# A change to a kernel

A Trainium2 kernel in raw Bass. Each change is traced through the code before it is run; then its result is given, and at the end why.

## The inputs

From the reference program:

~~~python
kernel_name = 'mk_gnn_preln_d1_gnn_r8_f48694'
_drawn_inputs = setup_inputs
def setup_inputs(seed: int=0):
    np.random.seed(seed)
    _w = jnp.asarray
    def _rec_inputs():
        import jax
        import jax.numpy as jnp
        _gk = jax.random.key(seed)
        x = -0.0003713 + 1 * jax.random.normal(jax.random.fold_in(_gk, 1), (12500, 128), jnp.float32)
        src = jax.random.randint(jax.random.fold_in(_gk, 2), (200000,), 0, 12500, jnp.int32)
        dst = jax.random.randint(jax.random.fold_in(_gk, 3), (200000,), 0, 12500, jnp.int32)
        _o = jnp.argsort(dst, stable=True)
        src = src[_o]
        dst = dst[_o]
        edge_attr_48 = -4.21973e-05 + 0.999841 * jax.random.normal(jax.random.fold_in(_gk, 11), (200000, 48), jnp.float32)
        return (x, src, dst, edge_attr_48)
    x, src, dst, edge_attr_48 = _rec_inputs()
    def _L0_gnn_setup():
        import jax, jax.numpy as jnp
        import numpy as np
        N_NODES = 12500
        N_EDGES = 200000
        NODE_DIM = 128
        EDGE_DIM = 48
        HID = 256
        OUT_DIM = 128
        IN_DIM = NODE_DIM + EDGE_DIM
        key = jax.random.key(seed)
        ks = jax.random.split(key, 10)
        def glorot(k, fan_in, fan_out):
            s = (6.0 / (fan_in + fan_out)) ** 0.5
            return jax.random.uniform(k, (fan_in, fan_out), jnp.float32, -s, s)
        return {'x': jax.random.normal(ks[0], (N_NODES, NODE_DIM), jnp.float32), 'edge_attr': jax.random.normal(ks[1], (N_EDGES, EDGE_DIM), jnp.float32), 'edge_index': jax.random.randint(ks[2], (2, N_EDGES), 0, N_NODES, jnp.int64), 'W1': glorot(ks[3], IN_DIM, HID), 'b1': jnp.zeros((HID,), jnp.float32), 'W2': glorot(ks[4], HID, HID), 'b2': jnp.zeros((HID,), jnp.float32), 'W3': glorot(ks[5], HID, OUT_DIM), 'b3': jnp.zeros((OUT_DIM,), jnp.float32)}
    _L0_gnn_all = _L0_gnn_setup()
    _L0_gnn_in = {k: v for k, v in _L0_gnn_all.items() if k in ('W1', 'b1', 'W2', 'b2', 'W3', 'b3')}
    del _L0_gnn_all
    return {'x': x, 'src': src, 'dst': dst, 'edge_attr_48': edge_attr_48, 'L0_gnn_W1': _L0_gnn_in['W1'], 'L0_gnn_b1': _L0_gnn_in['b1'], 'L0_gnn_W2': _L0_gnn_in['W2'], 'L0_gnn_b2': _L0_gnn_in['b2'], 'L0_gnn_W3': _L0_gnn_in['W3'], 'L0_gnn_b3': _L0_gnn_in['b3']}
def setup_inputs(seed=0):
    import zlib
    import numpy as np
    out = dict(_drawn_inputs(seed))
    spreads = {'L0_gnn_b1': (0.0, 0.273), 'L0_gnn_b2': (0.0, 0.1), 'L0_gnn_b3': (0.0, 0.1)}
    factors = {}
    for name, (base, spread) in spreads.items():
        noise = np.random.default_rng([zlib.crc32(name.encode()), seed]).standard_normal(out[name].shape)
        drawn = base * np.exp(spread * noise) if base else spread * noise
        out[name] = jnp.asarray(drawn.astype(out[name].dtype))
    for name, factor in factors.items():
        out[name] = (out[name] * factor).astype(out[name].dtype)
    return out
~~~

## The kernel

This version passes the check below. Parts that the changes do not touch are left out, as marked.

~~~python
from contextlib import ExitStack
import concourse.bass as bass
from concourse import mybir
ALU = mybir.AluOpType
ACT = mybir.ActivationFunctionType
AX = mybir.AxisListType
F32 = mybir.dt.float32
F32R = mybir.dt.float32r
I32 = mybir.dt.int32
def gnn_kernel(nc, x, dst, edge_attr, W1, b1, W2, b2, W3, b3, out):
    N, D = x.shape
    E, ED = edge_attr.shape
    HID = W1.shape[1]
    P = 128
    M = HID // P
    EPS = 1e-5
    PER = 4
    GROUP = P * PER
    NG = -(-E // GROUP)
    TAIL_P = (E - (NG - 1) * GROUP) // PER
    NPG = GROUP * N // E
    GPT = 14
    HALF = GPT // 2
    TILE = NPG * GPT
    TP = TILE // PER
    NT = -(-N // TILE)
    LAST_P = (N - (NT - 1) * TILE) // PER
    BANK = 512
    OVER = BANK - TILE
    WINDOW = 42
    REACH = (WINDOW - 1) / 2
    EARLY = 3
    SLACK = EARLY * NPG
    ROWS = 4
    FULL_ROWS = NG // P
    LAST_G = NG - FULL_ROWS * P
    FAR = float(1 << 20)
# ... lines 38 to 47 stand in the diff
        n = min(HALF, NG - g0)
        return n, min(n, NG - 1 - g0)
    def nodes_p(t):
        return LAST_P if isinstance(t, int) and t == NT - 1 else TP
    with ExitStack() as ctx:
        def sb(name, shape, dt=F32):
            return ctx.enter_context(nc.sbuf_tensor(name, shape, dt))
        def ps(name, shape, dt=F32):
            return ctx.enter_context(nc.psum_tensor(name, shape, dt))
        def sem(name):
            return ctx.enter_context(nc.semaphore(name))
        w1x_hi = sb("w1x_hi", [D, HID], F32R)
        w1x_lo = sb("w1x_lo", [D, HID], F32R)
        w1e_hi = sb("w1e_hi", [ROW2 + ED, HID], F32R)
        w1e_lo = sb("w1e_lo", [ROW2 + ED, HID], F32R)
        w2_hi = sb("w2_hi", [P, M, HID], F32R)
        w2_lo = sb("w2_lo", [P, M, HID], F32R)
# ... lines 65 to 68 left out
        zeros = sb("zeros", [P, 1])
        silu_try = sb("silu_try", [P, 1])
        ident = sb("ident", [P, P])
# ... lines 72 to 79 left out
        first_i = sb("first_i", [P, ROWS], I32)
        g = {n: sb("g_" + n, [P, ROWS]) for n in (
            "base", "middle", "minus_middle", "centre", "tilet", "tile", "tile_half", "pair", "parity",
# ... lines 83 to 85 left out
        rel = sb("rel", [P, NG, PER])
        offset_row = sb("offset_row", [1, ROWS * P], I32)
# ... lines 88 to 96 stand in the diff
        stats = sb("stats", [P, PER, 6])
        meanvar = sb("meanvar", [P, 2, PER, 2])
# ... lines 99 to 103 left out
        hT_hi = sb("hT_hi", [D, TILE], F32R)
        hT_lo = sb("hT_lo", [D, TILE], F32R)
        agg = sb("agg", [ED, TILE])
        agg_hilo = sb("agg_hilo", [ROW2 + ED, TILE], F32R)
        h = sb("h", [P, 2 * M, TILE])
        h1, h2 = h[:, 0:M], h[:, M:2 * M]
        h1_hi = sb("h1_hi", [P, M, TILE], F32R)
        h1_lo = sb("h1_lo", [P, M, TILE], F32R)
# ... lines 112 to 114 left out
        w2_in = load_w[:, 0:M * HID].rearrange("p (m n) -> p m n", m=M)
        w1x_in = load_w[:, M * HID:(M + 1) * HID]
        w1e_in = load_w[0:ROW2 + ED, (M + 1) * HID:(M + 2) * HID]
        gen_rel = h[:, :, :].rearrange("p m n -> p (m n)")[:, 0:NG * PER].rearrange(
            "p (g j) -> p g j", j=PER)
        tile_cols = xn[:, 1].rearrange("p q d -> p (q d)")[:, 0:TILE]
        tile_i = resid[:, 1].rearrange("p q d -> p (q d)")[:, 0:TILE].bitcast(I32)
        gen_raw = resid[:, 0].rearrange("p q d -> p (q d)")[:, 0:PER * ED].rearrange("p (j d) -> p j d", j=PER)
# ... lines 123 to 133 stand in the diff
        s_dst0 = sem("first_dst_rows_loaded")
        s_dst = sem("dst_loaded")
        s_pool_const = sem("pool_const")
        s_pool_zero = sem("pool_zero")
        s_idx = sem("index_step")
        s_small0 = sem("first_offsets_placed")
# ... lines 140 to 142 left out
        s_smallT = sem("small_transposed")
        s_off = sem("offsets_ready")
        s_relrow = sem("rel_rows_ready")
        s_relT = sem("rel_transposed")
        s_rel = sem("rel_ready")
# ... lines 148 to 153 left out
        s_carry0 = sem("carry_zeroed")
        s_carry0_act = sem("carry_zeroed_by_act")
# ... lines 156 to 162 stand in the diff
        s_agg_hi = sem("agg_hi_ready")
        s_agg_lo = sem("agg_lo_ready")
# ... lines 165 to 168 left out
        s_stats = sem("stats_ready")
# ... lines 170 to 180 left out
        s_h1 = sem("h1_ready")
        s_h1_hi = sem("h1_hi_ready")
        s_h1_lo = sem("h1_lo_ready")
        s_z2 = sem("z2_ready")
        s_h2 = sem("h2_ready")
# ... lines 186 to 189 left out
        def wait(eng, s, count):
            if isinstance(count, int) and count <= 0:
                return
            eng.wait_ge(s, count)
# ... lines 194 to 208 left out
        def has(i, lag, count):
            return not isinstance(i, int) or 0 <= i - lag < count
        def slot_turn(i, parity):
            return (i - parity) // 2 + 1
        @block.sync
        def _(sp):
            rows = dst[0:FULL_ROWS * P * GROUP].rearrange("(c r e) -> r c e", r=P, e=GROUP)
# ... lines 216 to 218 left out
            def load_edges(i, parity, half):
                n, full = groups_of(i, half)
                slot = 2 * parity + half
                wait(sp, s_summed, 2 * (i - 2) + half + 1)
                e0 = (i * GPT + half * HALF) * GROUP
                sp.dma_start(raw[:, slot, 0:full].rearrange("p g j d -> p g (j d)"),
                             edge_attr[bass.ds(e0, full * GROUP), :].rearrange(
                                 "(g p j) d -> p g (j d)", p=P, j=PER)).then_inc(s_edges[slot], 16)
                if full < n:
                    sp.dma_start(raw[0:TAIL_P, slot, full].rearrange("p j d -> p (j d)"),
                                 edge_attr[E - TAIL_P * PER:E, :].rearrange(
                                     "(p j) d -> p (j d)", j=PER)).then_inc(s_edges[slot], 16)
            def load_x(t, parity):
                wait(sp, s_plain, t - 1)
# ... lines 233 to 242 left out
            sp.dma_start(first_i[:, 0:FULL_ROWS], rows[:, :, 0], allow_slow_non_contiguous=True).then_inc(s_first, 16)
            sp.dma_start(dst_rows[:, 0, :], rows[:, 0, :]).then_inc(s_dst0, 16)
# ... lines 245 to 249 left out
            sp.dma_start(dst_rows[:, 1:FULL_ROWS, :], rows[:, 1:FULL_ROWS, :]).then_inc(s_dst, 16)
            sp.dma_start(dst_rows[0:LAST_G - 1, FULL_ROWS, :], last_rows).then_inc(s_dst, 16)
# ... lines 252 to 257 left out
            load_edges(1, 1, 0)
            sp.dma_start(w2_in, W2.rearrange("(m p) n -> p m n", p=P)).then_inc(s_weights, 16)
            sp.dma_start(w1x_in, W1[0:D, :]).then_inc(s_weights, 16)
            for a in (0, ROW2):
                sp.dma_start(w1e_in[a:a + ED, :], W1[D:D + ED, :]).then_inc(s_weights, 16)
            load_edges(1, 1, 1)
            sp.dma_start(b1c[:, :], b1.rearrange("(m p) -> p m", p=P), allow_slow_non_contiguous=True).then_inc(s_const, 16)
            sp.dma_start(b2c[:, :], b2.rearrange("(m p) -> p m", p=P), allow_slow_non_contiguous=True).then_inc(s_const, 16)
# ... lines 266 to 273 stand in the diff
                                 edge_attr[bass.ds(gr * GROUP, rows * PER), :].rearrange(
                                     "(p j) d -> p (j d)", j=PER)).then_inc(s_gen_raw, 16)
# ... lines 276 to 278 left out
                    load(gr, P)
                sp.wait_ge(s_gen_sum, (NG - 1) * NT)
# ... lines 281 to 292 stand in the diff
            sp.wait_ge(s_stored[0], 16 * (NT // 2))
            sp.wait_ge(s_stored[1], 16 * (NT // 2 + 1))
        WEIGHTS, CONSTS = 16 * 4, 16 * 4
        @block.gpsimd
        def _(pool):
            pool.iota(window_i[:, :], pattern=[[1, WINDOW]], base=0, channel_multiplier=0).then_inc(s_pool_const, 1)
            pool.iota(centre_i[:, :], pattern=[[NPG * P, ROWS]], base=0,
                      channel_multiplier=NPG).then_inc(s_pool_const, 1)
            pool.memset(zeros[:, :], 0.0).then_inc(s_pool_const, 1)
            pool.memset(ones, 1.0).then_inc(s_pool_const, 1)
            pool.wait_ge(s_pool_const, 4)
            pool.affine_select(out=ident[:, :], in_=ones, compare_op=ALU.is_equal, fill=0.0, base=0,
# ... lines 305 to 316 stand in the diff
                pool.wait_ge(s_eps, i + 1)
                wait(pool, s_xn, i - 1)
                wait(pool, s_nmr, i - 1)
                pool.tensor_tensor(rstd[0:np_, parity], vareps[0:np_, :], minus_half[0:np_, :],
                                   ALU.pow).then_inc(s_rstd, 1)
            def step(i, parity):
                if has(i, 0, NT):
# ... lines 324 to 329 stand in the diff
            def clear_bank(k):
                act.activation(agg_ps[0:ED, k, :], zeros[0:ED, :].broadcast_to([ED, BANK]),
                               ACT.Copy).then_inc(s_clear, 1)
            act.wait_ge(s_pool_const, 3)
            act.activation(silu_try[:, :], zeros[:, :], ACT.Silu)
            def clear_carry(k):
                a, b = ACT_ZEROS[k:k + 2]
                act.activation(agg_carry[:, a:b], zeros[0:ED, :].broadcast_to([ED, b - a]),
                               ACT.Copy).then_inc(s_carry0_act, 1)
# ... lines 339 to 353 stand in the diff
            act.activation(w2_hi[:, :, :].rearrange("p m n -> p (m n)"), w2_in.rearrange("p m n -> p (m n)"),
                           ACT.Copy).then_inc(s_w_hi, 1)
            act.activation(w1x_hi[:, :], w1x_in, ACT.Copy).then_inc(s_w_hi, 1)
            act.wait_ge(s_pool_zero, 3)
            for a in (0, ROW2):
                act.activation(w1e_hi[a:a + ED, :], w1e_in[a:a + ED, :], ACT.Copy).then_inc(s_w_hi, 1)
            def normalize(i, parity):
                np_ = nodes_p(i)
                act.wait_ge(s_x[parity], 16 * slot_turn(i, parity) + (16 if np_ != TP else 0))
                act.wait_ge(s_nmr, i + 1)
                wait(act, s_tp, i - 1)
                wait(act, s_plain, i - 1)
                for q in range(PER):
                    ln = act.activation(xn[0:np_, parity, q, :], x_t[0:np_, parity, q, :], ACT.Identity,
                                        bias=nmr[0:np_, parity, q:q + 1], scale=rstd[0:np_, parity, q:q + 1])
                ln.then_inc(s_xn, 1)
            def relu(t):
                n = PER * nodes_p(t)
                act.wait_ge(s_tp, t + 1)
                wait(act, s_z1, M * t)
                act.activation(hT_hi[:, 0:n], tp[:, 0:n], ACT.Relu).then_inc(s_hT, 1)
            def split_agg(t):
                n = PER * nodes_p(t)
                act.wait_ge(s_agg, t + 1)
                wait(act, s_z1, M * t)
                act.activation(agg_hilo[0:ED, 0:n], agg[:, 0:n], ACT.Copy).then_inc(s_agg_hi, 1)
            def activate2(t):
                n = PER * nodes_p(t)
# ... lines 382 to 395 stand in the diff
                    act.activation(h1_hi[:, m, 0:n], h1[:, m, 0:n], ACT.Copy).then_inc(s_h1_hi, 1)
            def step(i, parity):
# ... lines 398 to 415 stand in the diff
        def _(dve):
            links = [0]
# ... lines 418 to 422 left out
            link(*[dve.memset(tile[:, :], 0) for tile in (g["base"], farthest)])
            dve.wait_ge(s_pool_const, 2)
# ... lines 425 to 431 left out
            link(dve.tensor_scalar(g["pair"][:, :], g["tile_half"][:, :], MAGIC, -MAGIC, ALU.add, ALU.add),
                 dve.tensor_tensor(g["in_tile"][:, :], g["centre"][:, :], g["begin"][:, :], ALU.subtract))
            link(dve.scalar_tensor_tensor(g["parity"][:, :], g["pair"][:, :], -2.0, g["tile"][:, :],
                                          ALU.mult, ALU.add))
# ... lines 436 to 443 left out
            link(*[dve.tensor_copy(g["base"][0:r, c], first_i[0:r, c]) for r, c in row_sets])
# ... lines 445 to 456 left out
                 dve.scalar_tensor_tensor(g["before"][:, :], g["place"][:, :], 0.0, g["if_before"][:, :],
                                          ALU.is_lt, ALU.mult),
# ... lines 459 to 470 left out
            dve.scalar_tensor_tensor(g["placed"][:, 0:1], g["moved3"][:, 0:1], g["valid"][:, 0:1],
                                     g["at_centre"][:, 0:1], ALU.mult, ALU.add).then_inc(s_small0, 1)
# ... lines 473 to 475 left out
            def load_stats(i, parity):
                np_ = nodes_p(i)
                dve.wait_ge(s_x[parity], 16 * slot_turn(i, parity) + (16 if np_ != TP else 0))
                wait(dve, s_eps, i)
                wait(dve, s_nmr, i - 1)
                for q in range(PER):
                    st = dve.bn_stats(stats[0:np_, q, :], x_t[0:np_, parity, q, :])
                st.then_inc(s_stats, 1)
            def aggregate_stats(i, parity):
                np_ = nodes_p(i)
                for q in range(PER):
                    mv = dve.bn_aggr(meanvar[0:np_, parity, q, :], stats[0:np_, q, :])
                mv.then_inc(s_mv, 1)
                dve.wait_ge(s_mv, i + 1)
                wait(dve, s_rstd, i)
                dve.tensor_scalar(vareps[0:np_, :], meanvar[0:np_, parity, :, 1], EPS, None,
                                  ALU.add).then_inc(s_eps, 1)
            def shift_of_norm(i, parity):
                np_ = nodes_p(i)
                dve.wait_ge(s_rstd, i + 1)
                wait(dve, s_xn, i - 1)
                dve.scalar_tensor_tensor(nmr[0:np_, parity], meanvar[0:np_, parity, :, 0], -1.0,
                                         rstd[0:np_, parity], ALU.mult, ALU.mult).then_inc(s_nmr, 1)
            def onehot_of(i, parity, half):
                n, _ = groups_of(i, half)
                slot = 2 * parity + half
                cols = rel[:, :, :].rearrange("p g j -> p (g j)")[
# ... lines 503 to 506 left out
            def make_onehot(i, parity, half):
                wait(dve, s_summed, 2 * (i - 2) + half + 1)
                onehot_of(i, parity, half).then_inc(s_onehot, 1)
            def weights_lo():
                dve.wait_ge(s_w_hi, 4)
                dve.wait_ge(s_pool_zero, 4)
                for lo, whole, hi in (
                        (w2_lo[:, :, :].rearrange("p m n -> p (m n)"), w2_in.rearrange("p m n -> p (m n)"),
                         w2_hi[:, :, :].rearrange("p m n -> p (m n)")),
                        (w1x_lo[:, :], w1x_in, w1x_hi[:, :]),
                        (w1e_lo[0:ED, :], w1e_in[0:ED, :], w1e_hi[0:ED, :])):
                    dve.tensor_tensor(lo, whole, hi.bitcast(F32), ALU.subtract).then_inc(s_w_lo, 1)
            dve.wait_ge(s_small0T, 1)
            dve.tensor_copy(offset_row[:, 0:P], z3[0:1, 0, :]).then_inc(s_off0, 1)
            dve.wait_ge(s_rel, 1)
            make_onehot(0, 0, 0)
            make_onehot(0, 0, 1)
# ... lines 524 to 548 stand in the diff
                    chain[0] += 1
                    ins.then_inc(s_gen_chain, 1)
                    dve.wait_ge(s_gen_chain, chain[0])
                def turn(rounds, into, shift, sign):
                    for c in range(ROWS):
                        r = P if c < FULL_ROWS else LAST_G
                        dve.tensor_scalar(rel_rows[0:r, c, :], dst_rows[0:r, c, :], shift[0:r, c:c + 1], None,
                                          sign).then_inc(s_gen_rows, 1)
                    dve.wait_ge(s_gen_relT, ROWS * (rounds + 1))
# ... lines 558 to 564 stand in the diff
                step_of(dve.scalar_tensor_tensor(g["shift"][:, :], g["invalid"][:, :], FAR, g["middle"][:, :],
                                                 ALU.mult, ALU.add))
                dve.wait_ge(s_pool_zero, 4)
                step_of(dve.tensor_copy(tile_cols, tile_i))
# ... lines 569 to 577 stand in the diff
                        "p g j -> p (g j)")).then_inc(s_gen_chain, 1)
                    with dve.Fori(0, NT) as n:
# ... lines 580 to 589 left out
                        dve.tensor_scalar(gen_cols[:, :], gen_cols[:, :], -float(TILE), None,
                                          ALU.add).then_inc(s_gen_chain, 1)
                    dve.wait_ge(s_gen_chain, gr * (2 * NT + 1) + 2 * NT + 1 + before)
                with dve.Fori(0, NG) as gr:
                    group(gr)
            where_invalid(dve, mybir.EngineType.DVE, general_path)
# ... lines 596 to 602 stand in the diff
                dve.wait_ge(s_carry0_act, len(ACT_ZEROS) - 1)
                wait(dve, s_carried, t)
                wait(dve, s_agg_lo, t)
                dve.tensor_tensor(agg[:, 0:n], agg_ps[0:ED, parity, 0:n],
                                  agg_carry[:, bass.ds(t * TILE, n)], ALU.add).then_inc(s_agg, 1)
                if has(t, 0, NT - 1):
                    over = agg_carry[:, bass.ds((t + 1) * TILE, OVER)]
                    dve.tensor_tensor(over, agg_ps[0:ED, parity, TILE:BANK], over,
                                      ALU.add).then_inc(s_carried, 1)
            def agg_lo(t):
                n = PER * nodes_p(t)
                dve.wait_ge(s_agg_hi, t + 1)
                dve.tensor_tensor(agg_hilo[ROW2:ROW2 + ED, 0:n], agg[:, 0:n], agg_hilo[0:ED, 0:n].bitcast(F32),
                                  ALU.subtract).then_inc(s_agg_lo, 1)
            def relu_lo(t):
                n = PER * nodes_p(t)
                dve.wait_ge(s_hT, t + 1)
                wait(dve, s_z1, M * t)
                dve.scalar_tensor_tensor(hT_lo[:, 0:n], tp[:, 0:n], 0.0, hT_hi[:, 0:n].bitcast(F32),
                                         ALU.max, ALU.subtract).then_inc(s_hT_lo, 1)
            def h1_lo_part(t, m):
                n = PER * nodes_p(t)
                dve.wait_ge(s_h1_hi, M * t + m + 1)
                wait(dve, s_z2, M * t)
                dve.tensor_tensor(h1_lo[:, m, 0:n], h1[:, m, 0:n], h1_hi[:, m, 0:n].bitcast(F32),
                                  ALU.subtract).then_inc(s_h1_lo, 1)
            def add_x(t, parity):
                np_ = nodes_p(t)
                dve.wait_ge(s_xn, t + 1)
                wait(dve, s_out, t - 1)
# ... lines 633 to 636 left out
            def add_b3(t, parity):
# ... lines 638 to 641 left out
                dve.tensor_tensor(resid[0:np_, parity], resid[0:np_, parity],
                                  b3r[0:np_, :].unsqueeze(1).broadcast_to([np_, PER, D]),
                                  ALU.add).then_inc(s_resid, 1)
            def finish(t, parity):
# ... lines 646 to 648 left out
                wait(dve, s_stored[parity], 16 * (slot_turn(t, parity) - 1))
# ... lines 650 to 679 stand in the diff
        @block.tensor
        def _(pe):
            pe.wait_ge(s_pool_const, 6)
            n_groups = [P] * FULL_ROWS + [LAST_G]
            def turn_rows(c):
# ... lines 685 to 691 stand in the diff
            for _ in range(WARM0):
                pe.matmul(tp[:, 0:P], ident[:, :], ident[:, :], start=True, stop=True)
            pe.wait_ge(s_small0, 1)
# ... lines 695 to 711 stand in the diff
                def group(gr, rows):
                    with pe.Fori(0, NT) as n:
                        pe.wait_ge(s_gen_raw, (gr + 1) * 16)
                        pe.wait_ge(s_gen_onehot, gr * NT + n + 1)
                        for j in range(PER):
                            mm = pe.matmul(z3[0:ED, :, :].rearrange("p q d -> p (q d)")[:, 0:TILE],
                                           gen_raw[0:rows, j, :], gen_onehot[0:rows, j, :],
                                           start=(j == 0), stop=(j == PER - 1))
                        mm.then_inc(s_gen_sum, 1)
# ... lines 721 to 759 stand in the diff
                wait(pe, s_hT_lo, t)
                for q in range(PER):
                    tr = pe.transpose(tp[:, q * np_:(q + 1) * np_], xn[0:np_, parity, q, :],
                                      ident[0:np_, 0:np_])
                tr.then_inc(s_tp, 1)
# ... lines 765 to 771 stand in the diff
                    pe.wait_ge(s_weights, WEIGHTS)
# ... lines 773 to 801 stand in the diff
                np_ = nodes_p(t)
                wait(pe, s_out, t)
                pe.wait_ge(s_h2, M * t + M)
                for q in range(PER):
                    for k in range(M):
                        mm = pe.matmul(z3[0:np_, q, :], h2[:, k, q * np_:(q + 1) * np_],
                                       w3[:, k, :], start=(k == 0), stop=(k == M - 1))
                mm.then_inc(s_z3, 1)
            def step(i, parity):
                if has(i, 1, NT):
# ... lines 812 to 845 stand in the diff
    import numpy as _np
# ... lines 847 to 859 left out
~~~

## The check

Each version is built for the chip and then run in the instruction-level simulator with its race detector on. The run must end, and the outputs must be finite and agree with the reference within bounds. A version can fail by a data race, a semaphore race, a deadlock, NaN or inf, wrong values, a read of memory that it has not written, or a refusal by the build. The simulator fills memory that was never written with NaN and refuses most reads of bytes that still belong to an earlier tile.

## Change 1, to the kernel above

~~~diff
--- before.py
+++ after.py
@@ -38,10 +38,11 @@
     ROW2 = 64
     MAGIC = 1.5 * 2.0 ** 23
     assert N * GROUP == NPG * E and E % PER == 0 and N % PER == 0
-    assert (2 * HALF - EARLY) * PER * WINDOW >= PER * TILE
+    PAIRS = GPT // 2
+    STAGED = PAIRS * WINDOW
     assert WINDOW <= OVER and FULL_ROWS == ROWS - 1
-    LOOP_FIRST, LOOP_END = 4, 24
-    WARM0, WARM1, WARM2 = 10, 6, 4
+    LOOP_FIRST, LOOP_END = 4, 22
+    WARM0, WARM1 = 10, 6
     STEPS = NT + 2
     def groups_of(i, half):
         g0 = i * GPT + half * HALF if isinstance(i, int) else 0
@@ -88,9 +89,10 @@
         any_invalid = sb("any_invalid", [1, 1], I32)
         raw = sb("raw", [P, 4, HALF, PER, ED])
         onehot = sb("onehot", [P, 4, HALF * PER, WINDOW])
+        staged = sb("staged", [ROW2 + ED, 2, PAIRS, WINDOW])
         agg_carry = sb("agg_carry", [ED, NT * TILE + OVER])
-        POOL_ZEROS = 5 * TILE
-        ACT_ZEROS = (POOL_ZEROS, 10 * TILE, 15 * TILE, 21 * TILE, NT * TILE + OVER)
+        POOL_ZEROS = 2 * TILE
+        ACT_ZEROS = (POOL_ZEROS, 14 * TILE, 25 * TILE, NT * TILE + OVER)
         gen_onehot = onehot[:, 2:4].rearrange("p s e w -> p (s e w)")[:, 0:PER * TILE].rearrange(
             "p (j n) -> p j n", j=PER)
         x_t = sb("x_t", [P, 2, PER, D])
@@ -123,11 +125,15 @@
         gen_cols = sb("gen_cols", [P, PER])
         agg_ps = ps("agg_ps", [P, 2, BANK])
         tp = ps("tp", [P, BANK])
-        z1 = ps("z1", [P, M, BANK])
-        z2 = ps("z2", [P, M, BANK])
+        stage = ps("stage", [P, BANK])
+        z = ps("z", [P, M, BANK])
         z3 = ps("z3", [P, PER, D])
-        row_banks = (z1[:, 0, :], z1[:, 1, :], z2[:, 0, :], z2[:, 1, :])
-        invalid_sum = z2[0:1, 1, 500:502]
+        SPARE = 304
+        row_banks = (z[:, 0, :], z[:, 1, :], z3[:, :, :].rearrange("p q d -> p (q d)"),
+                     stage[:, SPARE:SPARE + PER * LAST_G])
+        invalid_sum = stage[0:1, 500:502]
+        def rows_turned(c):
+            return row_banks[c].rearrange("p (j r) -> p j r", j=PER)[:, :, 0:P if c < FULL_ROWS else LAST_G]
         s_weights = sem("weights_loaded")
         s_const = sem("const_loaded")
         s_first = sem("first_dst_loaded")
@@ -156,7 +162,9 @@
         s_edges = [sem(f"edges_loaded{k}") for k in range(4)]
         s_onehot = sem("onehot_ready")
         s_summed = sem("half_summed")
-        s_summed_part = sem("part_of_half_summed")
+        s_stage_clear = sem("stage_clear")
+        s_staged = sem("sums_staged")
+        s_placed = sem("batch_placed")
         s_closed = sem("bank_closed")
         s_clear = sem("bank_clear")
         s_agg = sem("agg_ready")
@@ -266,8 +274,9 @@
             sp.dma_start(b3r[:, :], b3.rearrange("(r n) -> r n", r=1).broadcast_to([P, D])).then_inc(s_const, 16)
             sp.dma_start(w3[:, :, :], W3.rearrange("(m p) n -> p m n", p=P)).then_inc(s_const, 16)
             load_x(1, 1)
-            for half in range(2):
-                load_edges(2, 0, half)
+            for t in (2, 3):
+                for half in range(2):
+                    load_edges(t, t % 2, half)
             def general_loads():
                 def load(gr, rows):
                     sp.dma_start(gen_raw[0:rows].rearrange("p j d -> p (j d)"),
@@ -281,12 +290,12 @@
                 load(NG - 1, TAIL_P)
             where_invalid(sp, mybir.EngineType.SP, general_loads)
             def step(i, parity):
-                if has(i, -2, NT):
-                    load_edges(i + 2, parity, 0)
+                if has(i, -3, NT):
+                    load_edges(i + 3, 1 - parity, 0)
                 if has(i, -1, NT):
                     load_x(i + 1, 1 - parity)
-                if has(i, -2, NT):
-                    load_edges(i + 2, parity, 1)
+                if has(i, -3, NT):
+                    load_edges(i + 3, 1 - parity, 1)
                 if has(i, 2, NT):
                     store(i - 2, parity)
             pipeline(sp, step)
@@ -305,12 +314,9 @@
                                pattern=[[-1, P]], channel_multiplier=1).then_inc(s_pool_const, 1)
             pool.memset(one[:, :], 1.0).then_inc(s_pool_const, 1)
             pool.memset(minus_half[:, :], -0.5).then_inc(s_pool_const, 1)
-            pool.wait_ge(s_pool_const, 5)
-            pool.wait_ge(s_small0, 1)
             pool.memset(agg_hilo[:, :].bitcast(F32), 0.0).then_inc(s_pool_zero, 1)
             pool.memset(w1e_hi[:, :].bitcast(F32), 0.0).then_inc(s_pool_zero, 1)
             pool.memset(w1e_lo[:, :].bitcast(F32), 0.0).then_inc(s_pool_zero, 1)
-            pool.iota(tile_i[:, :], pattern=[[1, TILE]], base=0, channel_multiplier=0).then_inc(s_pool_zero, 1)
             pool.memset(agg_carry[:, 0:POOL_ZEROS], 0.0).then_inc(s_carry0, 1)
             def rstd_of(i, parity):
                 np_ = nodes_p(i)
@@ -324,6 +330,7 @@
                     rstd_of(i, parity)
             pool.wait_ge(s_pool_const, 7)
             rstd_of(0, 0)
+            pool.iota(tile_i[:, :], pattern=[[1, TILE]], base=0, channel_multiplier=0).then_inc(s_pool_zero, 1)
             pipeline(pool, step)
         @block.scalar
         def _(act):
@@ -339,15 +346,20 @@
             def rel_of(c):
                 n = P if c < FULL_ROWS else LAST_G
                 act.wait_ge(s_relT, c + 1)
-                act.activation(rel[:, c * P:c * P + n, :],
-                               row_banks[c].rearrange("p (j r) -> p r j", j=PER)[:, 0:n, :],
+                act.activation(rel[:, c * P:c * P + n, :], rows_turned(c).rearrange("p j r -> p r j"),
                                ACT.Copy).then_inc(s_rel, 1)
+            def stage_sums(t, parity):
+                act.wait_ge(s_summed, 2 * t + 2)
+                wait(act, s_placed, t)
+                act.activation(staged[:, parity].rearrange("d k w -> d (k w)"), stage[0:ROW2 + ED, 0:STAGED],
+                               ACT.Copy).then_inc(s_staged, 1)
+            act.activation(stage[:, :], zeros[:, :].broadcast_to([P, BANK]), ACT.Copy).then_inc(s_stage_clear, 1)
             for k in range(2):
                 clear_bank(k)
             clear_carry(0)
             rel_of(0)
+            stage_sums(0, 0)
             clear_carry(1)
-            clear_carry(2)
             for c in range(1, ROWS):
                 rel_of(c)
             act.wait_ge(s_weights, WEIGHTS)
@@ -382,14 +394,14 @@
                 for m in range(M):
                     act.wait_ge(s_z2, M * t + m + 1)
                     wait(act, s_z3, t)
-                    act.activation(h2[:, m, 0:n], z2[:, m, 0:n], ACT.Silu,
+                    act.activation(h2[:, m, 0:n], z[:, m, 0:n], ACT.Silu,
                                    bias=b2c[:, m:m + 1]).then_inc(s_h2, 1)
             def activate1(t):
                 n = PER * nodes_p(t)
                 for m in range(M):
                     act.wait_ge(s_z1, M * t + m + 1)
                     wait(act, s_h1_lo, M * (t - 1) + m + 1)
-                    act.activation(h1[:, m, 0:n], z1[:, m, 0:n], ACT.Silu,
+                    act.activation(h1[:, m, 0:n], z[:, m, 0:n], ACT.Silu,
                                    bias=b1c[:, m:m + 1]).then_inc(s_h1, 1)
                     act.wait_ge(s_h1, M * t + m + 1)
                     wait(act, s_z2, M * t)
@@ -398,18 +410,21 @@
                 if has(i, 1, NT):
                     relu(i - 1)
                 if isinstance(i, int) and i == 1:
-                    clear_carry(3)
+                    clear_carry(2)
+                if has(i, 1, NT):
+                    split_agg(i - 1)
                 if has(i, 1, NT - 2):
                     act.wait_ge(s_carried, i)
                     clear_bank(1 - parity)
-                if has(i, 1, NT):
-                    split_agg(i - 1)
-                if has(i, 0, NT):
-                    normalize(i, parity)
                 if has(i, 2, NT):
                     activate2(i - 2)
                 if has(i, 1, NT):
                     activate1(i - 1)
+                if has(i, 0, NT):
+                    normalize(i, parity)
+                if has(i, -1, NT):
+                    stage_sums(i + 1, 1 - parity)
+            stage_sums(1, 1)
             normalize(0, 0)
             pipeline(act, step)
         @block.vector
@@ -524,25 +539,27 @@
             dve.wait_ge(s_dst, 64)
             for c in range(1, ROWS):
                 rows_of(c)
-            make_onehot(1, 1, 0)
-            load_stats(0, 0)
-            dve.wait_ge(s_stats, 1)
-            aggregate_stats(0, 0)
-            make_onehot(1, 1, 1)
             dve.wait_ge(s_relrow, ROWS)
             link(reduce_of(P, slice(1, FULL_ROWS)), reduce_of(LAST_G, slice(FULL_ROWS, ROWS)))
-            shift_of_norm(0, 0)
             link(dve.scalar_tensor_tensor(g["valid"][:, 1:ROWS], farthest[:, 1:ROWS], REACH, g["ok3"][:, 1:ROWS],
                                           ALU.is_le, ALU.mult))
             link(dve.tensor_tensor(g["chosen"][:, 1:ROWS], g["moved3"][:, 1:ROWS], g["valid"][:, 1:ROWS], ALU.mult),
                  dve.tensor_scalar(g["invalid"][:, :], g["valid"][:, :], -1.0, 1.0, ALU.mult, ALU.add))
             dve.tensor_tensor(g["placed"][:, 1:ROWS], g["chosen"][:, 1:ROWS], g["at_centre"][:, 1:ROWS],
                               ALU.add).then_inc(s_small, 1)
-            weights_lo()
+            make_onehot(1, 1, 0)
+            load_stats(0, 0)
+            dve.wait_ge(s_stats, 1)
+            aggregate_stats(0, 0)
+            make_onehot(1, 1, 1)
+            shift_of_norm(0, 0)
             dve.wait_ge(s_smallT, 1)
             dve.tensor_copy(offset_row[:, P:], z3[0:1, 1:ROWS, :].rearrange("p q d -> p (q d)"))
             dve.tensor_reduce(any_invalid[:, :], invalid_sum, AX.X, ALU.max).then_inc(s_off, 1)
+            weights_lo()
             dve.wait_ge(s_rel, ROWS)
+            for half in range(2):
+                make_onehot(2, 0, half)
             def general_path():
                 chain = [0]
                 def step_of(ins):
@@ -558,7 +575,7 @@
                     for c in range(ROWS):
                         r = P if c < FULL_ROWS else LAST_G
                         ins = dve.tensor_copy(into[:, c * P:c * P + r, :],
-                                              row_banks[c].rearrange("p (j r) -> p r j", j=PER)[:, 0:r, :])
+                                              rows_turned(c).rearrange("p j r -> p r j"))
                     step_of(ins)
                 dve.wait_ge(s_relT, ROWS)
                 step_of(dve.tensor_scalar(g["ok1"][:, :], g["valid"][:, :], FAR, None, ALU.mult))
@@ -569,9 +586,9 @@
                 dve.wait_ge(s_carry0, 1)
                 dve.wait_ge(s_carry0_act, len(ACT_ZEROS) - 1)
                 turn(0, gen_rel, g["ok1"], ALU.add)
-                dve.wait_ge(s_onehot, 4)
+                dve.wait_ge(s_onehot, 6)
                 turn(1, rel, g["shift"], ALU.subtract)
-                dve.wait_ge(s_summed_part, 1)
+                dve.wait_ge(s_summed, 4)
                 before = chain[0]
                 def group(gr):
                     dve.tensor_copy(gen_cols[:, :], gen_rel[:, bass.ds(gr, 1), :].rearrange(
@@ -596,7 +613,7 @@
             def carry_over(t, parity):
                 n = PER * nodes_p(t)
                 if isinstance(t, int) and t == NT - 1:
-                    dve.wait_ge(s_summed, 2 * NT)
+                    dve.wait_ge(s_placed, NT)
                 else:
                     dve.wait_ge(s_closed, t + 1)
                 dve.wait_ge(s_carry0, 1)
@@ -650,30 +667,28 @@
                 dve.tensor_tensor(out_t[0:np_, parity], z3[0:np_, :, :], resid[0:np_, parity],
                                   ALU.add).then_inc(s_out, 1)
             def step(i, parity):
-                if has(i, 2, NT):
-                    h1_lo_part(i - 2, 0)
+                if has(i, 1, NT):
+                    relu_lo(i - 1)
+                    carry_over(i - 1, 1 - parity)
                 if has(i, 0, NT):
                     load_stats(i, parity)
+                    dve.wait_ge(s_stats, i + 1)
                 if has(i, 1, NT):
-                    carry_over(i - 1, 1 - parity)
-                if has(i, 0, NT):
-                    dve.wait_ge(s_stats, i + 1)
-                if has(i, 2, NT):
-                    h1_lo_part(i - 2, 1)
+                    agg_lo(i - 1)
                 if has(i, 0, NT):
                     aggregate_stats(i, parity)
-                if has(i, 1, NT):
-                    relu_lo(i - 1)
-                    agg_lo(i - 1)
+                if has(i, -2, NT):
+                    make_onehot(i + 2, parity, 0)
                 if has(i, 0, NT):
                     shift_of_norm(i, parity)
-                if has(i, -1, NT):
-                    make_onehot(i + 1, 1 - parity, 0)
                 if has(i, 1, NT):
+                    h1_lo_part(i - 1, 0)
                     add_x(i - 1, 1 - parity)
+                    h1_lo_part(i - 1, 1)
+                if has(i, -2, NT):
+                    make_onehot(i + 2, parity, 1)
+                if has(i, 1, NT):
                     add_b3(i - 1, 1 - parity)
-                if has(i, -1, NT):
-                    make_onehot(i + 1, 1 - parity, 1)
                 if has(i, 2, NT):
                     finish(i - 2, parity)
             pipeline(dve, step)
@@ -685,7 +700,7 @@
                 r = n_groups[c]
                 pe.wait_ge(s_relrow, c + 1)
                 for j in range(PER):
-                    tr = pe.transpose(row_banks[c][:, j * P:j * P + r],
+                    tr = pe.transpose(rows_turned(c)[:, j, :],
                                       rel_rows[0:r, c, :].rearrange("r (p j) -> r j p", j=PER)[:, j, :],
                                       ident[0:r, 0:r])
                 tr.then_inc(s_relT, 1)
@@ -695,17 +710,13 @@
             pe.matmul(z3[0:1, 0, :], g["placed"][:, 0:1], ident[:, :], start=True, stop=True).then_inc(s_small0T, 1)
             turn_rows(0)
             for k in range(WARM1):
-                pe.matmul(tp[0:ED, 0:WINDOW], ident[:, 0:ED], ident[:, 0:WINDOW], start=True, stop=True)
-                pe.matmul(tp[ROW2:ROW2 + ED, 0:WINDOW], ident[:, 0:ED], ident[:, 0:WINDOW], start=True, stop=True,
-                          tile_position=(0, ROW2))
-            for k in range(WARM2):
                 pe.matmul(tp[:, 0:P], ident[:, :], ident[:, :], start=True, stop=True)
             def general_path():
                 for rounds in range(2):
                     for c, r in enumerate(n_groups):
                         pe.wait_ge(s_gen_rows, ROWS * rounds + c + 1)
                         for j in range(PER):
-                            tr = pe.transpose(row_banks[c][:, j * P:j * P + r],
+                            tr = pe.transpose(rows_turned(c)[:, j, :],
                                               rel_rows[0:r, c, :].rearrange("r (p j) -> r j p", j=PER)[:, j, :],
                                               ident[0:r, 0:r])
                         tr.then_inc(s_gen_relT, 1)
@@ -721,39 +732,58 @@
                 with pe.Fori(0, NG - 1) as gr:
                     group(gr, P)
                 group(NG - 1, TAIL_P)
-            def offsets_of(i):
-                count = sum(groups_of(i, half)[0] for half in range(2))
+            def batch_of(b):
+                t = isinstance(b, int)
+                first = 0 if t and b == 0 else -EARLY
+                last = sum(groups_of(b, half)[0] for half in range(2)) if t and b == NT - 1 else GPT - EARLY
+                return first, last
+            def offsets_of(b):
+                first, last = batch_of(b)
                 _, offsets = nc.values_load_multi_w_load_instructions(
-                    offset_row[0:1, bass.ds(i * GPT, count)], engines=[mybir.EngineType.PE],
+                    offset_row[0:1, bass.ds(b * GPT + first, last - first)], engines=[mybir.EngineType.PE],
                     min_val=0, max_val=2 * BANK - WINDOW,
                     skip_runtime_bounds_check_because="valid groups lie within SLACK of their tile")
                 return offsets
             banks = agg_ps[:, :, :].rearrange("p k n -> p (k n)")
             pe.wait_ge(s_clear, 2)
-            def sum_tile(i, parity, offsets):
-                sum_groups(i, parity, 0, offsets[0:HALF])
-                sum_groups(i, parity, 1, offsets[HALF:])
-            def sum_groups(i, parity, half, offsets, a=0, b=HALF):
-                n, full = groups_of(i, half)
-                slot = 2 * parity + half
-                if a == 0:
-                    pe.wait_ge(s_edges[slot], 16 * slot_turn(i, parity) + (16 if full < n else 0))
-                    pe.wait_ge(s_onehot, 2 * i + half + 1)
-                for k in range(a, min(b, n)):
-                    group = half * HALF + k
-                    rows = P if k < full else TAIL_P
-                    if group == GPT - EARLY and has(i, -1, NT):
-                        pe.wait_ge(s_clear, i + 2)
+            def sum_tile(i, parity):
+                counts = [groups_of(i, half) for half in range(2)]
+                total = sum(n for n, _ in counts)
+                wait(pe, s_staged, i)
+                for pair in range(PAIRS):
+                    for k in (2 * pair, 2 * pair + 1):
+                        n, full = counts[k // HALF]
+                        slot = 2 * parity + k // HALF
+                        if k % HALF == 0:
+                            pe.wait_ge(s_edges[slot], 16 * slot_turn(i, parity) + (16 if full < n else 0))
+                            pe.wait_ge(s_onehot, 2 * i + k // HALF + 1)
                     for j in range(PER):
-                        mm = pe.matmul(banks[0:ED, bass.ds(offsets[k], WINDOW)],
-                                       raw[0:rows, slot, k, j, :], onehot[0:rows, slot, k * PER + j, :],
-                                       start=False, stop=True, skip_group_check=True)
-                    if group == EARLY - 1 and has(i, 1, NT):
+                        for side in range(2):
+                            half, k = divmod(2 * pair + side, HALF)
+                            if 2 * pair + side < total:
+                                rows = P if k < counts[half][1] else TAIL_P
+                                at = ROW2 * side
+                                mm = pe.matmul(stage[at:at + ED, pair * WINDOW:(pair + 1) * WINDOW],
+                                               raw[0:rows, 2 * parity + half, k, j, :],
+                                               onehot[0:rows, 2 * parity + half, k * PER + j, :],
+                                               start=(pair == 0 and j == 0), stop=True, skip_group_check=True,
+                                               tile_position=(0, at))
+                                if 2 * pair + side == HALF - 1 and j == PER - 1:
+                                    mm.then_inc(s_summed, 1)
+                mm.then_inc(s_summed, 1)
+            def place_batch(b, parity, offsets):
+                first, last = batch_of(b)
+                pe.wait_ge(s_staged, b + 1)
+                wait(pe, s_clear, b + 1)
+                for offset, k in zip(offsets, range(first, last)):
+                    group = k % GPT
+                    at = ROW2 * (group % 2)
+                    mm = pe.matmul(banks[0:ED, bass.ds(offset, WINDOW)], ident[0:ROW2 + ED, at:at + ED],
+                                   staged[:, parity if k >= 0 else 1 - parity, group // 2, :],
+                                   start=False, stop=True, skip_group_check=True)
+                    if k == EARLY - 1 and has(b, 1, NT):
                         mm.then_inc(s_closed, 1)
-                if b < HALF:
-                    mm.then_inc(s_summed_part, 1)
-                else:
-                    mm.then_inc(s_summed, 1)
+                mm.then_inc(s_placed, 1)
             def transposes(t, parity):
                 np_ = nodes_p(t)
                 pe.wait_ge(s_xn, t + 1)
@@ -765,7 +795,6 @@
             def layer1(t):
                 n = PER * nodes_p(t)
                 pe.wait_ge(s_hT_lo, t + 1)
-                wait(pe, s_h1, M * t)
                 if isinstance(t, int) and t == 0:
                     pe.wait_ge(s_w_lo, 3)
                     pe.wait_ge(s_w_hi, 4)
@@ -773,29 +802,27 @@
                     pe.wait_ge(s_const, CONSTS)
                 for m in range(M):
                     cols = slice(m * P, (m + 1) * P)
-                    pe.matmul(z1[:, m, 0:n], w1x_hi[:, cols], hT_hi[:, 0:n], start=True, stop=False)
-                    pe.matmul(z1[:, m, 0:n], w1x_lo[:, cols], hT_hi[:, 0:n], start=False, stop=False)
-                    pe.matmul(z1[:, m, 0:n], w1x_hi[:, cols], hT_lo[:, 0:n], start=False, stop=False)
+                    wait(pe, s_h2, M * (t - 1) + m + 1)
+                    pe.matmul(z[:, m, 0:n], w1x_hi[:, cols], hT_hi[:, 0:n], start=True, stop=False)
+                    pe.matmul(z[:, m, 0:n], w1x_lo[:, cols], hT_hi[:, 0:n], start=False, stop=False)
+                    pe.matmul(z[:, m, 0:n], w1x_hi[:, cols], hT_lo[:, 0:n], start=False, stop=False)
                     if m == 0:
                         pe.wait_ge(s_agg_lo, t + 1)
-                    pe.matmul(z1[:, m, 0:n], w1e_hi[:, cols], agg_hilo[:, 0:n], start=False, stop=False)
-                    pe.matmul(z1[:, m, 0:n], w1e_lo[:, cols], agg_hilo[:, 0:n],
+                    pe.matmul(z[:, m, 0:n], w1e_hi[:, cols], agg_hilo[:, 0:n], start=False, stop=False)
+                    pe.matmul(z[:, m, 0:n], w1e_lo[:, cols], agg_hilo[:, 0:n],
                               start=False, stop=True).then_inc(s_z1, 1)
             def layer2(t):
                 n = PER * nodes_p(t)
-                wait(pe, s_h2, M * t)
-                for k in range(M):
-                    pe.wait_ge(s_h1_hi, M * t + k + 1)
-                    for m in range(M):
-                        pe.matmul(z2[:, m, 0:n], w2_hi[:, k, m * P:(m + 1) * P], h1_hi[:, k, 0:n],
-                                  start=(k == 0), stop=False)
-                        pe.matmul(z2[:, m, 0:n], w2_lo[:, k, m * P:(m + 1) * P], h1_hi[:, k, 0:n],
-                                  start=False, stop=False)
+                pe.wait_ge(s_h1, M * t + M)
                 for m in range(M):
+                    cols = slice(m * P, (m + 1) * P)
                     for k in range(M):
-                        if m == 0:
-                            pe.wait_ge(s_h1_lo, M * t + k + 1)
-                        mm = pe.matmul(z2[:, m, 0:n], w2_hi[:, k, m * P:(m + 1) * P], h1_lo[:, k, 0:n],
+                        pe.wait_ge(s_h1_hi, M * t + k + 1)
+                        pe.matmul(z[:, m, 0:n], w2_hi[:, k, cols], h1_hi[:, k, 0:n], start=(k == 0), stop=False)
+                        pe.matmul(z[:, m, 0:n], w2_lo[:, k, cols], h1_hi[:, k, 0:n], start=False, stop=False)
+                    for k in range(M):
+                        pe.wait_ge(s_h1_lo, M * t + k + 1)
+                        mm = pe.matmul(z[:, m, 0:n], w2_hi[:, k, cols], h1_lo[:, k, 0:n],
                                        start=False, stop=(k == M - 1))
                     mm.then_inc(s_z2, 1)
             def layer3(t):
@@ -812,34 +839,36 @@
                     layer1(i - 1)
                 if has(i, -1, NT):
                     offsets = offsets_of(i + 1)
+                    sum_tile(i + 1, 1 - parity)
                 if has(i, 2, NT):
                     layer3(i - 2)
                 if has(i, 0, NT):
                     transposes(i, parity)
                 if has(i, -1, NT):
-                    sum_tile(i + 1, 1 - parity, offsets)
+                    place_batch(i + 1, 1 - parity, offsets)
                 if has(i, 1, NT):
                     layer2(i - 1)
+            pe.wait_ge(s_stage_clear, 1)
+            sum_tile(0, 0)
             pe.wait_ge(s_off0, 1)
-            offsets = offsets_of(0)
-            sum_tile(0, 0, offsets)
-            offsets = offsets_of(1)
             for c in range(1, ROWS):
                 turn_rows(c)
-            sum_groups(1, 1, 0, offsets[0:HALF])
-            sum_groups(1, 1, 1, offsets[HALF:], 0, HALF - EARLY)
-            transposes(0, 0)
             pe.wait_ge(s_small, 1)
+            pe.wait_ge(s_rel, ROWS)
             for c in range(1, ROWS):
                 pe.matmul(z3[0:1, c, :], g["placed"][:, c:c + 1], ident[:, :], start=True, stop=True)
-            pe.wait_ge(s_rel, ROWS)
             for c in range(FULL_ROWS):
                 pe.matmul(invalid_sum[:, 0:1], g["invalid"][:, c:c + 1], one[:, :],
-                          start=(c == 0), stop=(c == FULL_ROWS - 1))
+                          start=False, stop=True, skip_group_check=True)
             pe.matmul(invalid_sum[:, 1:2], g["invalid"][0:LAST_G, FULL_ROWS:ROWS], one[0:LAST_G, :],
-                      start=True, stop=True, skip_group_check=True).then_inc(s_smallT, 1)
+                      start=False, stop=True, skip_group_check=True).then_inc(s_smallT, 1)
+            sum_tile(1, 1)
+            transposes(0, 0)
+            first_offsets = offsets_of(0)
+            offsets = offsets_of(1)
             where_invalid(pe, mybir.EngineType.PE, general_path)
-            sum_groups(1, 1, 1, offsets[HALF:], HALF - EARLY, HALF)
+            place_batch(0, 0, first_offsets)
+            place_batch(1, 1, offsets)
             pipeline(pe, step)
 _INS = ["x", "dst", "edge_attr_48", "L0_gnn_W1", "L0_gnn_b1", "L0_gnn_W2", "L0_gnn_b2", "L0_gnn_W3", "L0_gnn_b3"]
 def kernel(**inputs):
~~~

### Trace

1. Hunks in diff order.
 - Constants: `PAIRS`, `STAGED`, loop bounds, warm-up counts.
 - SBUF: new `staged`; the zeroing of `agg_carry` is repartitioned.
 - PSUM: `z1` and `z2` merge into `z`; `stage` is new; `row_banks` and `invalid_sum` move.
 - Semaphores: `s_summed_part` goes; `s_stage_clear`, `s_staged`, `s_placed` arrive.
 - SP: edges are loaded three tiles ahead.
 - Pool: two waits go and the `tile_i` iota moves.
 - ACT: `stage_sums` is new and the step is reordered.
 - DVE: prologue and step are reordered; `carry_over` waits on `s_placed` for the last tile.
 - PE: `sum_tile` writes `stage`, `place_batch` writes `agg_ps`; `layer1`, `layer2` and the prologue change.

2. Numbers. NG = 391, NPG = 32, TILE = 448, NT = 28, LAST_G = 7, TAIL_P = 80, LAST_P = 101. PAIRS = 7 and STAGED = 294. The fourth row bank takes `stage` columns 304 to 332, and `invalid_sum` columns 500 to 502. Before, PSUM held agg 2, tp 1, z1 2, z2 2 and z3 1, which is 8 banks. Now it is 2 + 1 + 1 + 2 + 1 = 7, so it fits. `staged` adds 2·7·42·4 = 2352 bytes per partition, which is small growth.

3. Are the bits in `stage` right? `start=(pair == 0 and j == 0)` fires once for partitions 0:48 and once for 64:112. The Trainium skill's PSUM page says a first matmul clears the bits over the whole bank for the quadrants written: 0 and 1, then 2 and 3. Later pairs at j = 0 find clear bits and overwrite, and j = 1 to 3 add. Rows 48 to 63 keep the zeros written by ACT under `s_stage_clear`, so the copy of `stage[0:ROW2 + ED, 0:STAGED]` reads written data. The accumulation closes.

4. Is `invalid_sum` right with `start=False`? `sum_tile(0, 0)` cleared quadrant 0's bits across the whole bank, and no sum reaches column 500. `turn_rows(3)` writes only 304 to 332. The first column-500 matmul overwrites and the next two add. Column 501 overwrites once. Closed.

5. Pool: the removed wait on `s_small0` preceded memsets of buffers with no earlier writer. `tile_i` lies in `resid[:, 1]`. Its iota follows `rstd_of(0, 0)`, which needs `s_eps` 1 from `aggregate_stats(0, 0)`. DVE issues that before `weights_lo()`, which waits `s_pool_zero` 4. The chain has no cycle.

6. Edge slots: `load_edges(3, 1, half)` waits `s_summed >= 2·(3-2)+half+1`, which is 3 or 4, from `sum_tile(1, 1)`. `make_onehot(2, 0, half)` waits 1 or 2, from `sum_tile(0, 0)`. `sum_tile(1, 1)` needs `s_onehot` 3 and 4, issued by DVE before its `s_smallT` wait. These waits can all be met.

7. Is the shared `stage` bank ordered between engines? After `sum_tile(0, 0)`, ACT's `stage_sums(0, 0)` reads columns 0 to 294. PE goes to `s_off0` and `turn_rows(1)` to `turn_rows(3)`; the last writes columns 304 to 332 of the same bank after waiting only `s_relrow`. No printed PE wait on `s_staged` stands between. Likewise, after `s_smallT` DVE reduces `invalid_sum` while PE enters `sum_tile(1, 1)`, which waits `s_staged` 1 and the one-hots, not `s_off`. The bytes are disjoint, but the PSUM page counts same-bank, same-quadrant overlap of two engines as a collision. This is a possible conflict that depends on timing.

8. Prologue trips of ACT. `stage_sums(0, 0)` waits `s_summed` 2, and `wait(act, s_placed, 0)` returns at once because `count <= 0`. It increments `s_staged` to 1. After the weight copies the end of ACT's prologue reads:
 `stage_sums(1, 1)`, `normalize(0, 0)`, `pipeline(act, step)`.
 `stage_sums(1, 1)` waits `s_summed >= 4` and then `wait(act, s_placed, t)` with t = 1, so `s_placed >= 1`. That is a real wait.

9. Who raises `s_placed` to 1? The only printed increment is the end of `place_batch`: `mm.then_inc(s_placed, 1)`. The first call is `place_batch(0, 0, first_offsets)` on PE. PE's order before it is `sum_tile(1, 1)`, `transposes(0, 0)`, `offsets_of(0)`, `offsets_of(1)`, `where_invalid(...)`, `place_batch(0, 0, ...)`.

10. Can PE get past `transposes(0, 0)`? It begins `pe.wait_ge(s_xn, t + 1)`, which is `s_xn >= 1`. `s_xn` is raised by `ln.then_inc(s_xn, 1)` in `normalize`, and ACT's first such call is `normalize(0, 0)`, after `stage_sums(1, 1)`. So ACT waits for `s_placed` 1 before it can normalize, and PE waits for `s_xn` 1 before it can place. Each engine runs its wait in its own program order.

11. Could another line break the cycle? In the old prologue `transposes(0, 0)` had no ACT wait on PE placement in front of `normalize(0, 0)`, so it ran. `stage_sums` for t = 1 writes slot 1, which nothing has read, so the reuse formula is stricter than needed here. Still, `wait` skips only counts of 0 or less. No second incrementer of either semaphore appears. SP, Pool and DVE do not touch them except to wait. The cycle stands, and it depends on neither data nor timing.

12. Steady state, briefly. At step i ACT issues `stage_sums(i + 1)`, needing `s_placed` i + 1 from batch i, which PE placed in the previous step, so the formula works there. `place_batch(27)` covers groups -3 to 12, since the last tile has 391 - 378 = 13 groups. Group 13 is skipped by `2 * pair + side < total`, so its `stage` columns on side 1 keep older finite data that is not placed. `layer1` waits `s_h2` per bank before it reuses `z`, and `layer2` waits `s_h1` M·t + M before it overwrites `z`. These close.

13. Ranking. The circular wait between `s_placed` and `s_xn` is certain on every schedule and comes before any stored output. The `stage` bank overlaps come earlier in the program but depend on timing and on how disjoint columns are judged. The forecast is a hang in the prologue, with a bank conflict on `stage` as the lesser alternative.

Verdict before the run: it deadlocks (chance of passing: 3 in 100).

### Result

The version failed with a data race.

~~~text
PsumBankConflict: PSUM bank conflict (core 0): Activation READ(stage) and the earlier PE WRITE(stage) both use PSUM bank 3, partitions 0-31, and nothing orders them: the earlier instruction is PE instruction #89 and engine Activation is only synchronized with PE instructions through #77.
Prior Instruction I-1789 :  PE Matmult out=[dt.float32@stage_set+325:[[512, 128], [1, 7]]] in=[dt.float32@ident_set:[[128, 7], [1, 7]], dt.float32@rel_rows_set+1539:[[2048, 7], [4, 128]]] start_tensor_calc=True stop_tensor_calc=True is_transpose=True tile_size=(32, 128) tile_position=(0, 0)  update:S[rel_transposed]++1
Current Instruction I-362 : ACT Activation wait:S[half_summed]>=2 out=[dt.float32@staged_set:[[588, 112], [1, 294]]] in=[dt.float32@stage_set:[[512, 112], [1, 294]], 0, 1, 0] func=ActivationFunctionType.Copy  update:S[sums_staged]++1
~~~

## Trying a fix

Step 7 found this: PE #89, `turn_rows(3)` at `stage` column 325, meets `stage_sums(0, 0)`, ordered only through PE #77. PE needs `s_staged` before those transposes, `s_off` before `sum_tile(1, 1)`, and `s_staged` 2 in its general path. Steps 8 to 11's cycle goes once the reader-less `s_placed` wait is skipped.

~~~diff
--- before.py
+++ after.py
@@ -351,5 +351,6 @@
             def stage_sums(t, parity):
                 act.wait_ge(s_summed, 2 * t + 2)
-                wait(act, s_placed, t)
+                if not isinstance(t, int) or t > 1:
+                    wait(act, s_placed, t)
                 act.activation(staged[:, parity].rearrange("d k w -> d (k w)"), stage[0:ROW2 + ED, 0:STAGED],
                                ACT.Copy).then_inc(s_staged, 1)
@@ -713,4 +714,5 @@
                 pe.matmul(tp[:, 0:P], ident[:, :], ident[:, :], start=True, stop=True)
             def general_path():
+                pe.wait_ge(s_staged, 2)
                 for rounds in range(2):
                     for c, r in enumerate(n_groups):
@@ -852,4 +854,5 @@
             sum_tile(0, 0)
             pe.wait_ge(s_off0, 1)
+            pe.wait_ge(s_staged, 1)
             for c in range(1, ROWS):
                 turn_rows(c)
@@ -863,4 +866,5 @@
             pe.matmul(invalid_sum[:, 1:2], g["invalid"][0:LAST_G, FULL_ROWS:ROWS], one[0:LAST_G, :],
                       start=False, stop=True, skip_group_check=True).then_inc(s_smallT, 1)
+            pe.wait_ge(s_off, 1)
             sum_tile(1, 1)
             transposes(0, 0)
~~~

PE now writes the row transposes after ACT's first copy, and starts tile 1's sums after DVE has read `invalid_sum`. Neither wait closes a cycle: the copy needs only tile 0's sums, and `s_off` needs nothing from `sum_tile(1, 1)`. ACT's second copy writes an unread slot, so it can precede normalization. The general path waits without a cycle. The remaining risk is an ordering that lies in a left-out line, or a later fault hidden until now. Chance of passing: 74 in 100.

The patched version passed the check.

The run confirms the edits together, the skipped `s_placed` wait included, not each alone; it was not run on a chip. The patch cures the conflict, with more order than needed: `pe.wait_ge(s_staged, 1)` also holds `turn_rows(1)` and `turn_rows(2)`, which write `z` and `z3`, so their overlap with the first copy is given up. The wait for `s_off` is not excess: without it nothing orders `sum_tile(1, 1)` after the DVE read of `invalid_sum` in the same bank. The try was wrong that PE needs `s_staged` 2 in its general path: PE gets there after `transposes(0, 0)`, which waits for `s_xn` 1, and ACT raises that after `stage_sums(1, 1)`. That wait adds no order, and no result shows the general path being taken.

## Why change 1 failed

By the message, accesses of two engines to one bank and quadrant conflict when nothing orders them, here at disjoint columns. Before the change the fourth row bank and `invalid_sum` lay in `z2`, while the sums went to `agg_ps`.

A chip would be harmed if the accesses coincide: the PSUM page reports error 1004 and mostly wrong data for the colliding reader. The overlap depends on timing.

The trace in hindsight. Step 7 found the real pair and called it "a possible conflict that depends on timing", which holds for a chip but not for the check. Step 13 is wrong: it ranked the pair under the hang and let it depend "on how disjoint columns are judged", which step 7 had already settled. The assumption was that the checker needs an actual overlap. The message asks only whether "nothing orders them", so the missing wait is enough for a refusal, and the transposes stand before the circular wait in PE's program.

The deadlock of steps 8 to 11 is real by the printed waits, but the run stopped at the bank conflict before it could show. The patched version skips the `s_placed` wait for t = 1, whose slot has no earlier reader.

Step 4 settled bits only and left the `invalid_sum` reduce to step 7, which rightly noted that `sum_tile(1, 1)` does not wait for `s_off`. The patched version adds that wait and keeps `invalid_sum` in `stage`.

To carry over. When spare columns of a PSUM bank are given to a second use, check that accesses of any two engines to that bank and quadrant are ordered, by a wait or a chain of waits; on a chip two reads can collide as well. For this checker a missing order was enough to refuse, so rank it by program position against any later deadlock.
